# A change to a kernel

A Trainium2 kernel in Tile for eight cores. Each change is traced through the code before it is run; then its result is given, and at the end why.

## The inputs

From the reference program:

~~~python
kernel_name = 'mk_cond_seq_d1_seqx_r2_88543b'
~~~

The reference program's inputs, by name, type and shape, before any split over the cores:

~~~text
x: bfloat16 [4, 1024, 512]
cond_1024: bfloat16 [4, 512]
L0_cond_ln_g: bfloat16 [512]
L0_cond_ln_b: bfloat16 [512]
L0_cond_Wg: bfloat16 [512, 512]
L0_cond_bg: bfloat16 [512]
L0_cond_Wb: bfloat16 [512, 512]
L0_cond_bb: bfloat16 [512]
L0_cond_Wqkv: bfloat16 [1536, 512]
L0_cond_bqkv: bfloat16 [1536]
L0_cond_Wp: bfloat16 [512, 512]
L0_cond_bp: bfloat16 [512]
L0_cond_W1: bfloat16 [2048, 512]
L0_cond_b1: bfloat16 [2048]
L0_cond_W2: bfloat16 [512, 2048]
L0_cond_b2: bfloat16 [512]
~~~

## The kernel

This version passes the check below. Lines that stand in the diff are not repeated here, as marked.

~~~python
import concourse.bass as bass
import concourse.tile as tile
from concourse import mybir
from concourse.libnrt import (
    PhysicalAddress,
    get_dma_mask_from_physical,
    logical_to_physical_core_id,
)
from concourse.masks import make_identity
BF = mybir.dt.bfloat16
F32 = mybir.dt.float32
ACTF = mybir.ActivationFunctionType
# ... lines 13 to 21 stand in the diff
        "cond_1024": (("core_a", "core_b"), None),
    }
def _peer(arm, rank):
    lg = arm.logical - arm.logical % 8 + rank
    phys = logical_to_physical_core_id(lg, arm.node_id_4)
    pa = PhysicalAddress.from_phys(phys, node_id=arm.node_id_4)
    mask = get_dma_mask_from_physical(arm.pa.phys, phys)
# ... lines 29 to 37 stand in the diff
        tc.sbuf_pool(name="work", bufs=2) as wp,
        tc.psum_pool(name="ps_s", bufs=2) as ps_s,
# ... lines 40 to 315 stand in the diff
~~~

## The check

Each version is built for the chip and then run in the instruction-level simulator with its race detector on. The run must end, and the outputs must be finite and agree with the reference within bounds. A version can fail by a data race, a semaphore race, a deadlock, NaN or inf, wrong values, a read of memory that it has not written, or a refusal by the build. The simulator fills memory that was never written with NaN and refuses most reads of bytes that still belong to an earlier tile. Tile gives a tile its slot at its first write; tiles of one tag take their slots in the order in which the code first writes them, while other ready work may be reordered; a deadlock over slots is found when the kernel is built.

## Change 1, to the kernel above

~~~diff
--- before.py
+++ after.py
@@ -13,9 +13,12 @@
 ALU = mybir.AluOpType
 POOL = mybir.EngineType.Pool
 SP = mybir.EngineType.SP
+PE = mybir.EngineType.PE
+ACT = mybir.EngineType.Activation
+DVE = mybir.EngineType.DVE
 EPS = 1e-5
 SHIFT = 64.0
-QTILES = ((0, 3), (3, 1))
+INV = 1.0 / 512.0 ** 0.5
 def input_shard_spec():
     return {
         "x": (("core_a", "core_b"), "hbm", None),
@@ -29,9 +32,6 @@
     return pa.pnc, pa.rid, mask
 def kernel(tc, ins, outs):
     nc = tc.nc
-    x, cond = ins["x"], ins["cond_1024"]
-    out = outs[0]
-    W = lambda n: ins["L0_cond_" + n]
     with (
         tc.sbuf_pool(name="const", bufs=1) as cp,
         tc.sbuf_pool(name="pbuf", bufs=6) as pp,
@@ -40,276 +40,440 @@
         tc.psum_pool(name="ps_o", bufs=1) as ps_o,
         tc.psum_pool(name="ps_m", bufs=1) as ps_m,
     ):
-        KV = [cp.tile([128, 512 + 4 * 132], BF, name=f"kv{g}") for g in range(4)]
-        KVr = [cp.tile([128, 512 + 4 * 132], BF, name=f"kvr{g}") for g in range(4)]
-        rx = [cp.tile([128, 7, 512], BF, name=f"rx{t}") for t in range(4)]
-        yt = [cp.tile([128, 512], BF, name=f"y{t}") for t in range(4)]
+        k = _Kernel()
+        k.tc, k.nc, k.ins, k.out = tc, nc, ins, outs[0]
+        k.cp, k.pp, k.wp, k.ps_s, k.ps_o, k.ps_m = cp, pp, wp, ps_s, ps_o, ps_m
+        k.KV = [[cp.tile([128, 512 + 4 * 132], BF, name=f"kv{s}{g}") for g in range(4)] for s in range(2)]
+        k.rx = [cp.tile([128, 7, 512], BF, name=f"rx{t}") for t in range(3)]
+        k.rx3 = [cp.tile([128, 7, 256], BF, name=f"rx3{t}") for t in range(2)]
+        k.y = [cp.tile([128, 512], BF, name=f"y{t}") for t in range(3)]
+        k.y3 = [cp.tile([128, 256], BF, name=f"y3{t}") for t in range(2)]
         with tc.collective(
             replica_groups=[list(range(8))],
-            shared_outs=[t[:] for t in KVr] + [t[:] for t in rx],
-            sems=8,
+            shared_outs=[t[:] for t in k.KV[1] + k.rx + k.rx3],
+            sems=9,
         ) as cc:
-            _body(tc, ins, out, cc, cp, pp, wp, ps_s, ps_o, ps_m, KV, KVr, rx, yt)
-def _body(tc, ins, out, cc, cp, pp, wp, ps_s, ps_o, ps_m, KV, KVr, rx, yt):
-    nc = tc.nc
-    x, cond = ins["x"], ins["cond_1024"]
-    W = lambda n: ins["L0_cond_" + n]
-    wg = cp.tile([128, 4, 512], BF, name="wg")
-    wb = cp.tile([128, 4, 512], BF, name="wb")
-    wp_n = cp.tile([128, 4, 512], BF, name="wp_n")
-    wq_n = cp.tile([128, 4, 3, 512], BF, name="wq_n")
-    xs = cp.tile([128, 4, 512], BF, name="xs")
-    condb = cp.tile([128, 512], BF, name="condb")
-    vecs = cp.tile([4, 4 * 128 + 384], BF, name="vecs")
-    bpb = cp.tile([128, 512], BF, name="bpb")
-    xr = x[0, :, :].rearrange("(t p) d -> p t d", p=128)
-    wqr = W("Wqkv")[:, :].rearrange("(t p c) d -> p t c d", t=4, c=3)
-    nat = lambda n: W(n)[:, :].rearrange("(t p) d -> p t d", p=128)
-    nc.sync.dma_start(out=condb[:], in_=cond[0:1, :].partition_broadcast(128) if hasattr(cond[0:1, :], "partition_broadcast") else cond[0:1, :].to_broadcast([128, 512]))
-    nc.scalar.dma_start(out=wg[:], in_=nat("Wg"))
-    nc.sync.dma_start(out=xs[:, 0:2, :], in_=xr[:, 0:2, :])
-    nc.sync.dma_start(out=xs[:, 2:4, :], in_=xr[:, 2:4, :])
-    nc.scalar.dma_start(out=wq_n[:, 0, :, :], in_=wqr[:, 0, :, :])
-    for i, n in enumerate(("ln_g", "ln_b", "bg", "bb")):
-        nc.gpsimd.dma_start(out=vecs[:, i * 128:(i + 1) * 128], in_=W(n)[:].rearrange("(t p) -> t p", t=4))
-    nc.gpsimd.dma_start(out=vecs[:, 512:896], in_=W("bqkv")[:].rearrange("(t p) -> t p", t=4))
-    nc.sync.dma_start(out=wb[:], in_=nat("Wb"))
-    for g in range(1, 4):
-        nc.sync.dma_start(out=wq_n[:, g, :, :], in_=wqr[:, g, :, :])
-    nc.sync.dma_start(out=wp_n[:], in_=nat("Wp"))
-    bp1 = W("bp")[:].rearrange("(o d) -> o d", o=1)
-    nc.sync.dma_start(out=bpb[:], in_=bp1.partition_broadcast(128) if hasattr(bp1, "partition_broadcast") else bp1.to_broadcast([128, 512]))
-    ident = cp.tile([128, 128], BF, name="ident")
-    make_identity(nc, ident[:])
-    ident4 = ident[0:4, 0:4]
-    identf = cp.tile([128, 128], F32, name="identf")
-    nc.gpsimd.tensor_copy(out=identf[:], in_=ident[:])
-    onesf = cp.tile([128, 128], F32, name="onesf")
-    nc.gpsimd.memset(onesf[:], 1.0)
-    for g in range(4):
-        vv = KV[g][:, 512:].rearrange("p (t h e) -> p t h e", t=4, h=4)
-        nc.gpsimd.memset(vv[:, :, :, 32:33], 1.0)
-    vps = ps_m.tile([128, 1024], BF, name="vps", tag="m")
-    for i in range(4):
-        nc.tensor.transpose(vps[:, i * 4:(i + 1) * 4], vecs[:, i * 128:(i + 1) * 128], ident4)
-    bq3 = vecs[:, 512:896].rearrange("t (p c) -> t p c", c=3)
-    for c in range(3):
-        nc.tensor.transpose(vps[:, 16 + c * 4:20 + c * 4], bq3[:, :, c], ident4)
-    vT = cp.tile([128, 28], F32, name="vT")
-    nc.vector.tensor_copy(out=vT[:], in_=vps[:, 0:28])
-    lng, lnb, bg, bb = (vT[:, i * 4:(i + 1) * 4] for i in range(4))
-    bq, bv = vT[:, 16:20], vT[:, 24:28]
-    gam = cp.tile([128, 4], F32, name="gam")
-    bet = cp.tile([128, 4], F32, name="bet")
-    for src, dst in ((wg, gam), (wb, bet)):
-        for t in range(4):
-            junk = wp.tile([128, 512], BF, name="junk")
-            nc.vector.scalar_tensor_tensor(
-                out=junk[:], in0=src[:, t, :], scalar=1.0, in1=condb[:],
-                op0=ALU.mult, op1=ALU.mult, accum_out=dst[:, t:t + 1])
-    A = cp.tile([128, 4], F32, name="A")
-    C = cp.tile([128, 4], F32, name="C")
-    Cb = cp.tile([128, 4], BF, name="Cb")
-    nc.vector.tensor_add(out=gam[:], in0=gam[:], in1=bg)
-    nc.vector.tensor_mul(out=A[:], in0=gam[:], in1=lng)
-    nc.vector.tensor_add(out=bet[:], in0=bet[:], in1=bb)
-    nc.vector.tensor_mul(out=C[:], in0=gam[:], in1=lnb)
-    nc.vector.tensor_add(out=C[:], in0=C[:], in1=bet[:])
-    nc.vector.tensor_copy(out=Cb[:], in_=C[:])
-    epst = cp.tile([128, 1], F32, name="epst")
-    nc.vector.memset(epst[:], EPS)
-    mv = cp.tile([128, 4, 2], F32, name="mv")
-    for t in range(4):
-        st = wp.tile([128, 6], F32, name="st")
-        nc.vector.bn_stats(out=st[:], in_=xs[:, t, :])
-        nc.vector.bn_aggr(out=mv[:, t, :], in_=st[:])
-    lnv = cp.tile([128, 4], F32, name="lnv")
-    rstd = cp.tile([128, 4], F32, name="rstd")
-    nc.scalar.activation(lnv[:], mv[:, :, 1], ACTF.Ln, bias=epst[:])
-    nc.scalar.activation(rstd[:], lnv[:], ACTF.Exp, scale=-0.5)
-    xh = cp.tile([128, 4, 512], BF, name="xh")
-    for t in range(4):
-        nc.vector.tensor_scalar(out=xh[:, t, :], in0=xs[:, t, :], scalar1=mv[:, t, 0:1],
-                                scalar2=rstd[:, t:t + 1], op0=ALU.subtract, op1=ALU.mult)
-    hT = cp.tile([128, 4, 512], BF, name="hT")
-    for k in range(4):
-        tp = ps_s.tile([128, 3072], BF, name="tp", tag="s")
-        for t in range(4):
-            nc.tensor.transpose(tp[:, t * 128:(t + 1) * 128], xh[:, t, k * 128:(k + 1) * 128], ident[:])
-        nc.vector.tensor_scalar(out=hT[:, k, :], in0=tp[:, 0:512], scalar1=A[:, k:k + 1],
-                                scalar2=None, op0=ALU.mult)
-    wT = cp.tile([128, 4, 3, 4, 128], BF, name="wT")
-    qT = cp.tile([128, 4, 512], BF, name="qT")
-    qb = cp.tile([128, 4], F32, name="qb")
-    vb = cp.tile([128, 4], F32, name="vb")
-    def make_wT(g):
+            k.cc = cc
+            with tc.manual_schedule(engines={PE, ACT, DVE, POOL}):
+                k.head()
+                k.main()
+class _Kernel:
+    def W(self, n):
+        return self.ins["L0_cond_" + n]
+    def head(self):
+        tc, nc, cp, wp = self.tc, self.nc, self.cp, self.wp
+        W = self.W
+        x, cond = self.ins["x"], self.ins["cond_1024"]
+        wg = cp.tile([128, 4, 512], BF, name="wg")
+        wb = cp.tile([128, 4, 512], BF, name="wb")
+        wp_n = self.wp_n = cp.tile([128, 4, 512], BF, name="wp_n")
+        wq_n = self.wq_n = cp.tile([128, 4, 3, 512], BF, name="wq_n")
+        xs = self.xs = cp.tile([128, 4, 512], BF, name="xs")
+        condb = cp.tile([128, 512], BF, name="condb")
+        vecs = cp.tile([4, 4 * 128 + 384], BF, name="vecs")
+        bpb = self.bpb = cp.tile([128, 512], BF, name="bpb")
+        xr = x[0, :, :].rearrange("(t p) d -> p t d", p=128)
+        wqr = W("Wqkv")[:, :].rearrange("(t p c) d -> p t c d", t=4, c=3)
+        nat = lambda n: W(n)[:, :].rearrange("(t p) d -> p t d", p=128)
+        v4 = lambda n: W(n)[:].rearrange("(t p) -> t p", t=4)
+        nc.scalar.dma_start(out=condb[:], in_=cond[0:1, :].partition_broadcast(128))
+        nc.scalar.dma_start(out=wg[:], in_=nat("Wg"))
+        nc.scalar.dma_start(out=wq_n[:, 0, :, :], in_=wqr[:, 0, :, :])
+        nc.sync.dma_start(out=xs[:, 0:2, :], in_=xr[:, 0:2, :])
+        nc.sync.dma_start(out=xs[:, 2:4, :], in_=xr[:, 2:4, :])
+        for i, n in enumerate(("ln_g", "bg", "ln_b", "bb")):
+            nc.sync.dma_start(out=vecs[:, i * 128:(i + 1) * 128], in_=v4(n))
+        nc.sync.dma_start(out=vecs[:, 512:896], in_=v4("bqkv"))
+        nc.sync.dma_start(out=wb[:], in_=nat("Wb"))
+        for g in range(1, 4):
+            nc.sync.dma_start(out=wq_n[:, g, :, :], in_=wqr[:, g, :, :])
+        nc.sync.dma_start(out=wp_n[:], in_=nat("Wp"))
+        nc.sync.dma_start(out=bpb[:], in_=W("bp")[:].rearrange("(o d) -> o d", o=1).partition_broadcast(128))
+        zer = cp.tile([128, 512], BF, name="zer")
+        nc.vector.memset(zer[:], 0.0)
+        ident = self.ident = cp.tile([128, 128], BF, name="ident")
+        make_identity(nc, ident[:])
+        ident4 = ident[0:4, 0:4]
+        ones1 = self.ones1 = cp.tile([1, 128], BF, name="ones1")
+        nc.vector.memset(ones1[:], 1.0)
+        epst = cp.tile([128, 1], F32, name="epst")
+        nc.vector.memset(epst[:], EPS)
+        for g in range(4):
+            vv = self.KV[0][g][:, 512:].rearrange("p (t h e) -> p t h e", t=4, h=4)
+            nc.vector.memset(vv[:, :, :, 32:33], 1.0)
+        warm = cp.tile([128, 1], F32, name="warm")
+        nc.scalar.activation(warm[:], epst[:], ACTF.Exp)
+        wps = self.ps_o.tile([128, 512], F32, name="wps", tag="o")
+        def busy(n):
+            for _ in range(n):
+                nc.tensor.matmul(wps[:], lhsT=zer[:, 0:128], rhs=zer[:], start=True, stop=True, skip_group_check=True)
+        wT = self.wT = cp.tile([128, 4, 3, 4, 128], BF, name="wT")
+        hT = self.hT = cp.tile([128, 4, 512], BF, name="hT")
+        self.qT = cp.tile([128, 4, 512], BF, name="qT")
+        self.qb = cp.tile([128, 4], F32, name="qb")
+        self.vb = cp.tile([128, 4], F32, name="vb")
+        gam = cp.tile([128, 4], F32, name="gam")
+        bet = cp.tile([128, 4], F32, name="bet")
+        A = self.A = cp.tile([128, 4], F32, name="A")
+        C = self.C = cp.tile([128, 4], F32, name="C")
+        Cb = self.Cb = cp.tile([128, 4], BF, name="Cb")
+        mv = cp.tile([128, 4, 2], F32, name="mv")
+        rstd = cp.tile([128, 4], F32, name="rstd")
+        xh = cp.tile([128, 4, 512], BF, name="xh")
+        gm = cp.tile([128, 8, 512], BF, name="gm")
+        vT = cp.tile([128, 28], F32, name="vT")
+        lng, bg, lnb, bb = (vT[:, i * 4:(i + 1) * 4] for i in range(4))
+        self.bq, self.bv = vT[:, 16:20], vT[:, 24:28]
+        def accum(i, src, dst):
+            jk = wp.tile([128, 512], BF, name="jk", tag="jk")
+            nc.scalar.activation(jk[:], src, ACTF.Copy, accum_out=dst)
+        tw = self.ps_s.tile([128, 3, 1024], BF, name="tw", tag="s")
+        busy(8)
+        for c in (1, 0, 2):
+            for k in range(4):
+                nc.tensor.transpose(tw[:, c, k * 128:(k + 1) * 128], wq_n[:, 0, c, k * 128:(k + 1) * 128], ident[:])
+        vps = self.ps_m.tile([128, 1024], BF, name="vps", tag="m")
+        for i in range(4):
+            nc.tensor.transpose(vps[:, i * 4:(i + 1) * 4], vecs[:, i * 128:(i + 1) * 128], ident4)
+        bq3 = vecs[:, 512:896].rearrange("t (p c) -> t p c", c=3)
         for c in range(3):
-            tp = ps_m.tile([128, 1024], BF, name="wtp", tag="m")
+            nc.tensor.transpose(vps[:, 16 + c * 4:20 + c * 4], bq3[:, :, c], ident4)
+        busy(5)
+        for t in (0, 1):
+            nc.gpsimd.tensor_mul(out=gm[:, t, :], in0=wg[:, t, :], in1=condb[:])
+        for t in range(4):
+            st = wp.tile([128, 6], F32, name="st", tag="st")
+            nc.vector.bn_stats(out=st[:], in_=xs[:, t, :])
+            nc.vector.bn_aggr(out=mv[:, t, :], in_=st[:])
+        nc.gpsimd.tensor_scalar(out=rstd[:], in0=mv[:, :, 1], scalar1=EPS, scalar2=-0.5, op0=ALU.add, op1=ALU.pow)
+        for t in (2, 3):
+            nc.vector.tensor_mul(out=gm[:, t, :], in0=wg[:, t, :], in1=condb[:])
+        nc.vector.tensor_copy(out=vT[:], in_=vps[:, 0:28])
+        for t in range(4):
+            nc.gpsimd.tensor_mul(out=gm[:, 4 + t, :], in0=wb[:, t, :], in1=condb[:])
+        accum(0, gm[:, 0, :], gam[:, 0:1])
+        nc.scalar.activation(wT[:, 0, 1, :, :], tw[:, 1, 0:512], ACTF.Copy)
+        accum(1, gm[:, 1, :], gam[:, 1:2])
+        nc.scalar.activation(wT[:, 0, 0, :, :], tw[:, 0, 0:512], ACTF.Copy)
+        accum(2, gm[:, 2, :], gam[:, 2:3])
+        accum(3, gm[:, 3, :], gam[:, 3:4])
+        nc.scalar.activation(wT[:, 0, 2, :, :], tw[:, 2, 0:512], ACTF.Copy)
+        for t in range(4):
+            nc.vector.tensor_scalar(out=xh[:, t, :], in0=xs[:, t, :], scalar1=mv[:, t, 0:1],
+                                    scalar2=rstd[:, t:t + 1], op0=ALU.subtract, op1=ALU.mult)
+            if t == 2:
+                nc.vector.tensor_add(out=gam[:], in0=gam[:], in1=bg)
+                nc.vector.tensor_mul(out=A[:], in0=gam[:], in1=lng)
+        th = self.ps_s.tile([128, 3, 2, 512], BF, name="th", tag="s")
+        for t in range(4):
             for k in range(4):
-                nc.tensor.transpose(tp[:, k * 128:(k + 1) * 128], wq_n[:, g, c, k * 128:(k + 1) * 128], ident[:])
-            nc.vector.tensor_copy(out=wT[:, g, c, :, :], in_=tp[:, 0:512])
-    def project(g):
-        bps = ps_m.tile([128, 512], F32, name="bps", tag="m")
+                nc.tensor.transpose(th[:, k // 2, k % 2, t * 128:(t + 1) * 128], xh[:, t, k * 128:(k + 1) * 128], ident[:])
+        for k in range(4):
+            if k % 2 == 0:
+                nc.vector.tensor_scalar(out=hT[:, k, :], in0=th[:, k // 2, k % 2, :], scalar1=A[:, k:k + 1],
+                                        scalar2=None, op0=ALU.mult)
+            else:
+                nc.scalar.activation(hT[:, k, :], th[:, k // 2, k % 2, :], ACTF.Copy, scale=A[:, k:k + 1])
+        tv = self.ps_m.tile([128, 2, 512], BF, name="tv", tag="m")
+        for i, c in enumerate((1, 0)):
+            for k in range(4):
+                nc.tensor.transpose(tv[:, i, k * 128:(k + 1) * 128], wq_n[:, 1, c, k * 128:(k + 1) * 128], ident[:])
+        pj = self.ps_s.tile([128, 3, 512], F32, name="pj0", tag="s")
+        for k in range(4):
+            nc.tensor.matmul(pj[:, 0, :], lhsT=wT[:, 0, 1, k, :], rhs=hT[:, k, :], start=(k == 0), stop=(k == 3))
+        for t in range(4):
+            accum(4 + t, gm[:, 4 + t, :], bet[:, t:t + 1])
+        nc.vector.tensor_copy(out=self.KV[0][0][:, 0:512], in_=pj[:, 0, :])
+        for k in range(4):
+            nc.tensor.matmul(pj[:, 1, :], lhsT=wT[:, 0, 0, k, :], rhs=hT[:, k, :], start=(k == 0), stop=(k == 3))
+        nc.vector.tensor_add(out=bet[:], in0=bet[:], in1=bb)
+        nc.vector.tensor_mul(out=C[:], in0=gam[:], in1=lnb)
+        nc.vector.tensor_add(out=C[:], in0=C[:], in1=bet[:])
+        nc.vector.tensor_copy(out=Cb[:], in_=C[:])
+        for i, c in enumerate((1, 0)):
+            nc.scalar.activation(wT[:, 1, c, :, :], tv[:, i, :], ACTF.Copy)
+        b = self.ps_o.tile([128, 512], F32, name="b0", tag="o")
+        self.bias_mm(0, b)
+        nc.vector.tensor_scalar(out=self.qT[:, 0, :], in0=pj[:, 1, :], scalar1=self.qb[:, 0:1], scalar2=None, op0=ALU.add)
+        for t in range(4):
+            for k in range(4):
+                nc.tensor.matmul(pj[:, 2, t * 128:(t + 1) * 128], lhsT=hT[:, k, t * 128:(t + 1) * 128],
+                                 rhs=wT[:, 0, 2, k, :], start=(t == 0 and k == 0), stop=(k == 3), skip_group_check=True)
+        self.v_evac(0, pj[:, 2, :])
+        scr = nc.dram_tensor("ac_scr", [2, 512], F32)
+        self.Abc = cp.tile([128, 512], F32, name="Abc")
+        self.Cbc = cp.tile([128, 512], F32, name="Cbc")
+        for i, (v, dst) in enumerate(((A, self.Abc), (C, self.Cbc))):
+            nc.sync.dma_start(out=scr[i, :].rearrange("(k p) -> p k", p=128), in_=v[:])
+            nc.sync.dma_start(out=dst[:], in_=scr[i:i + 1, :].partition_broadcast(128))
+    def bias_mm(self, g, b):
+        nc = self.nc
         for i, c in enumerate((0, 2)):
             for k in range(4):
-                nc.tensor.matmul(bps[:, i:i + 1], lhsT=wT[:, g, c, k, :], rhs=Cb[:, k:k + 1],
+                nc.tensor.matmul(b[:, i:i + 1], lhsT=self.wT[:, g, c, k, :], rhs=self.Cb[:, k:k + 1],
                                  start=(i == 0 and k == 0), stop=(k == 3), skip_group_check=True)
-        nc.vector.tensor_add(out=qb[:, g:g + 1], in0=bps[:, 0:1], in1=bq[:, g:g + 1])
-        nc.vector.tensor_add(out=vb[:, g:g + 1], in0=bps[:, 1:2], in1=bv[:, g:g + 1])
-        for c in (1, 0):
-            pj = ps_m.tile([128, 512], F32, name="pj", tag="m")
-            for k in range(4):
-                nc.tensor.matmul(pj[:], lhsT=wT[:, g, c, k, :], rhs=hT[:, k, :], start=(k == 0), stop=(k == 3))
-            if c == 0:
-                nc.vector.tensor_scalar(out=qT[:, g, :], in0=pj[:], scalar1=qb[:, g:g + 1], scalar2=None, op0=ALU.add)
+        nc.vector.tensor_add(out=self.qb[:, g:g + 1], in0=b[:, 0:1], in1=self.bq[:, g:g + 1])
+        nc.vector.tensor_scalar(out=self.vb[:, g:g + 1], in0=b[:, 1:2], scalar1=self.bv[:, g:g + 1], scalar2=INV,
+                                op0=ALU.add, op1=ALU.mult)
+    def v_evac(self, g, ps):
+        nc, cc = self.nc, self.cc
+        vv = self.KV[0][g][:, 512:].rearrange("p (t h e) -> p t h e", t=4, h=4)
+        nc.vector.tensor_copy(out=vv[:, :, :, 0:32], in_=ps.rearrange("p (t h e) -> p t h e", t=4, h=4))
+        for arm in self.tc.SwitchCoreId([POOL]):
+            pid, rid, mask = _peer(arm, (arm.logical % 8) ^ 1)
+            cc.remote_dma(self.KV[1][g][:], self.KV[0][g][:], remote_sem=cc.sems[g], pid=pid, routing_id=rid,
+                          dma_engine_mask=mask)
+        cc.wait_inc(cc.sems[g], 16, acquire=[self.KV[1][g][:]])
+    def wT_piece(self, g, c):
+        nc = self.nc
+        m = self.ps_m.tile([128, 1024], BF, name="wtp", tag="m")
+        for k in range(4):
+            nc.tensor.transpose(m[:, k * 128:(k + 1) * 128], self.wq_n[:, g, c, k * 128:(k + 1) * 128], self.ident[:])
+        nc.vector.tensor_copy(out=self.wT[:, g, c, :, :], in_=m[:, 0:512])
+    def wpT_piece(self, c):
+        nc = self.nc
+        m = self.ps_m.tile([128, 1024], BF, name="wptp", tag="m")
+        for d in range(4):
+            nc.tensor.transpose(m[:, d * 128:(d + 1) * 128], self.wp_n[:, d, c * 128:(c + 1) * 128], self.ident[:])
+        nc.vector.tensor_copy(out=self.wpT[:, c, :], in_=m[:, 0:512])
+    def bias_piece(self, g):
+        self.bias_mm(g, self.ps_m.tile([128, 512], F32, name="bps", tag="m"))
+    def proj_pieces(self, g, c):
+        nc, st = self.nc, {}
+        def piece(k):
+            if k == 0:
+                st["m"] = self.ps_m.tile([128, 512], F32, name="pj", tag="m")
+            m = st["m"]
+            if c < 2:
+                nc.tensor.matmul(m[:], lhsT=self.wT[:, g, c, k, :], rhs=self.hT[:, k, :], start=(k == 0), stop=(k == 3))
             else:
-                nc.vector.tensor_copy(out=KV[g][:, 0:512], in_=pj[:])
-        pv = ps_m.tile([128, 512], F32, name="pvj", tag="m")
-        for t in range(4):
-            for k in range(4):
-                nc.tensor.matmul(pv[:, t * 128:(t + 1) * 128], lhsT=hT[:, k, t * 128:(t + 1) * 128],
-                                 rhs=wT[:, g, 2, k, :], start=(t == 0 and k == 0), stop=(k == 3), skip_group_check=True)
-        vv = KV[g][:, 512:].rearrange("p (t h e) -> p t h e", t=4, h=4)
-        nc.vector.tensor_copy(out=vv[:, :, :, 0:32], in_=pv[:].rearrange("p (t h e) -> p t h e", t=4, h=4))
-        for arm in tc.SwitchCoreId([POOL]):
-            pid, rid, mask = _peer(arm, (arm.logical % 8) ^ 1)
-            cc.remote_dma(KVr[g][:], KV[g][:], remote_sem=cc.sems[g], pid=pid, routing_id=rid, dma_engine_mask=mask)
-        cc.wait_inc(cc.sems[g], 16, acquire=[KVr[g][:]])
-    o_sb = cp.tile([128, 4, 512], BF, name="o_sb")
-    INV = 1.0 / (512.0 ** 0.5)
-    def fills(ph, g):
-        q0, nq = QTILES[ph]
-        per = 4 // nq if nq < 3 else 1
-        res = []
-        for src in (0, 1):
-            for k0 in range(0, 4, per):
-                for h in range(4):
-                    res.append((g, h, [(src, k0 + i) for i in range(per)]))
-        return res
-    def attention(ph, groups, hook=None):
-        q0, nq = QTILES[ph]
-        wid = nq * 128
-        seq = [f for g in groups for f in fills(ph, g)]
-        opsum = {}
-        first = {}
-        left = {g: sum(len(f[2]) for f in seq if f[0] == g) * nq for g in groups}
-        for i in range(0, len(seq), 3):
-            sl = seq[i:i + 3]
-            s = ps_s.tile([128, 3, 512], F32, name="s", tag="s")
-            for b, (g, h, units) in enumerate(sl):
-                for j, (src, kt) in enumerate(units):
-                    kk = (KV, KVr)[src][g]
-                    nc.tensor.matmul(
-                        s[:, b, j * wid:(j + 1) * wid],
-                        lhsT=kk[32 * h:32 * h + 32, kt * 128:(kt + 1) * 128],
-                        rhs=qT[32 * h:32 * h + 32, g, q0 * 128:q0 * 128 + wid],
-                        start=True, stop=True, tile_position=(32 * h, 0), skip_group_check=True)
-            n = len(sl)
-            used = len(sl[0][2]) * wid
-            p = pp.tile([128, 3, 512], BF, name="p", tag="p")
-            nc.scalar.activation(p[:, 0:n, 0:used], s[:, 0:n, 0:used], ACTF.Exp, bias=nshift[:])
-            for b, (g, h, units) in enumerate(sl):
-                if g not in opsum:
-                    opsum[g] = ps_o.tile([128, 512], F32, name="o", tag="o")
-                    first[g] = True
-                o = opsum[g]
-                for j, (src, kt) in enumerate(units):
-                    kk = (KV, KVr)[src][g]
-                    vv = kk[:, 512:].rearrange("p (t h e) -> p t h e", t=4, h=4)
-                    for q in range(nq):
-                        left[g] -= 1
-                        nc.tensor.matmul(
-                            o[:, q * 132 + h * 33:q * 132 + h * 33 + 33],
-                            lhsT=p[:, b, j * wid + q * 128:j * wid + (q + 1) * 128],
-                            rhs=vv[:, kt, h, :],
-                            start=first[g], stop=(left[g] == 0), skip_group_check=True)
-                        first[g] = False
-                if left[g] == 0:
-                    ov = o[:, 0:nq * 132].rearrange("p (q h e) -> p q h e", q=nq, h=4)
-                    rc = wp.tile([128, 3, 4, 1], F32, name="rc")
-                    nc.vector.reciprocal(out=rc[:, 0:nq], in_=ov[:, :, :, 32:33])
-                    for q in range(nq):
-                        nc.vector.scalar_tensor_tensor(
-                            out=o_sb[:, q0 + q, g * 128:(g + 1) * 128].rearrange("p (h e) -> p h e", h=4),
-                            in0=ov[:, q, :, 0:32], scalar=INV,
-                            in1=rc[:, q].to_broadcast([128, 4, 32]),
-                            op0=ALU.mult, op1=ALU.mult)
-    nshift = cp.tile([128, 1], F32, name="nshift")
-    nc.vector.memset(nshift[:], -SHIFT)
-    wpT = cp.tile([128, 4, 512], BF, name="wpT")
-    def make_wpT():
-        for c in range(4):
-            tp = ps_m.tile([128, 1024], BF, name="wptp", tag="m")
-            for d in range(4):
-                nc.tensor.transpose(tp[:, d * 128:(d + 1) * 128], wp_n[:, d, c * 128:(c + 1) * 128], ident[:])
-            nc.vector.tensor_copy(out=wpT[:, c, :], in_=tp[:, 0:512])
-    Abc = cp.tile([128, 512], F32, name="Abc")
-    Cbc = cp.tile([128, 512], F32, name="Cbc")
-    xb = cp.tile([128, 4, 512], F32, name="xb")
-    def make_tail_consts():
-        for v, dst in ((A, Abc), (C, Cbc)):
-            dps = ps_m.tile([128, 512], F32, name="dps", tag="m")
-            for k in range(4):
-                dg = wp.tile([128, 128], F32, name="dg")
-                nc.gpsimd.tensor_scalar(out=dg[:], in0=identf[:], scalar1=v[:, k:k + 1], scalar2=0.0,
-                                        op0=ALU.mult, op1=ALU.add)
-                nc.tensor.matmul(dps[:, k * 128:(k + 1) * 128], lhsT=onesf[:], rhs=dg[:],
-                                 start=(k == 0), stop=True, skip_group_check=True)
-            nc.vector.tensor_copy(out=dst[:], in_=dps[:])
-        bps = ps_m.tile([128, 512], F32, name="bp_ps", tag="m")
-        for c in range(4):
-            vbb = wp.tile([128, 128], BF, name="vbb")
-            nc.gpsimd.tensor_scalar(out=vbb[:], in0=onesf[:], scalar1=vb[:, c:c + 1], scalar2=INV,
-                                    op0=ALU.mult, op1=ALU.mult)
-            nc.tensor.matmul(bps[:], lhsT=vbb[:], rhs=wpT[:, c, :], start=(c == 0), stop=(c == 3))
-        bpe = cp.tile([128, 512], F32, name="bpe")
-        nc.vector.tensor_add(out=bpe[:], in0=bps[:], in1=bpb[:])
-        for t in range(4):
-            nc.gpsimd.tensor_add(out=xb[:, t, :], in0=xs[:, t, :], in1=bpe[:])
-    def finish(t):
-        tp = ps_m.tile([128, 1024], BF, name="otp", tag="m")
-        for c in range(4):
-            nc.tensor.transpose(tp[:, c * 128:(c + 1) * 128], o_sb[:, t, c * 128:(c + 1) * 128], ident[:])
-        oT = wp.tile([128, 512], BF, name="oT")
-        nc.vector.tensor_copy(out=oT[:], in_=tp[:, 0:512])
-        pr = ps_m.tile([128, 512], F32, name="pr", tag="m")
-        for c in range(4):
-            nc.tensor.matmul(pr[:], lhsT=oT[:, c * 128:(c + 1) * 128], rhs=wpT[:, c, :], start=(c == 0), stop=(c == 3))
-        h1 = wp.tile([128, 512], F32, name="h1")
-        nc.vector.tensor_add(out=h1[:], in0=pr[:], in1=xb[:, t, :])
-        st = wp.tile([128, 6], F32, name="st2")
-        mv2 = wp.tile([128, 2], F32, name="mv2")
-        nc.vector.bn_stats(out=st[:], in_=h1[:])
+                for j in range(4):
+                    nc.tensor.matmul(m[:, k * 128:(k + 1) * 128], lhsT=self.hT[:, j, k * 128:(k + 1) * 128],
+                                     rhs=self.wT[:, g, 2, j, :], start=(k == 0 and j == 0), stop=(j == 3),
+                                     skip_group_check=True)
+            if k == 3:
+                if c == 0:
+                    nc.vector.tensor_scalar(out=self.qT[:, g, :], in0=m[:], scalar1=self.qb[:, g:g + 1],
+                                            scalar2=None, op0=ALU.add)
+                elif c == 1:
+                    nc.vector.tensor_copy(out=self.KV[0][g][:, 0:512], in_=m[:])
+                else:
+                    self.v_evac(g, m[:])
+        return [lambda k=k: piece(k) for k in range(4)]
+    def oT_piece(self, g):
+        nc = self.nc
+        m = self.ps_m.tile([128, 1024], BF, name="otp", tag="m")
+        for t in range(3):
+            nc.tensor.transpose(m[:, t * 128:(t + 1) * 128], self.o_sb[:, t, g * 128:(g + 1) * 128], self.ident[:])
+        nc.vector.tensor_scalar(out=self.oT[:, g, 0:384], in0=m[:, 0:384], scalar1=INV, scalar2=self.vb[:, g:g + 1],
+                                op0=ALU.mult, op1=ALU.add)
+    def out_pieces(self, t):
+        nc, wp, st = self.nc, self.wp, {}
+        def a(half):
+            if not half:
+                st["m"] = self.ps_m.tile([128, 512], F32, name="pr", tag="m")
+            for c in (0, 1) if not half else (2, 3):
+                nc.tensor.matmul(st["m"][:], lhsT=self.oT[:, c, t * 128:(t + 1) * 128], rhs=self.wpT[:, c, :],
+                                 start=(c == 0), stop=(c == 3))
+            if half:
+                h1 = wp.tile([128, 512], F32, name="h1", tag="h1")
+                nc.vector.tensor_add(out=h1[:], in0=st["m"][:], in1=self.xb[:, t, :])
+                self.norm2(h1[:], t)
+        return [lambda: a(0), lambda: a(1)]
+    def norm2(self, h1, t):
+        nc, wp = self.nc, self.wp
+        st = wp.tile([128, 6], F32, name="st2", tag="st2")
+        mv2 = wp.tile([128, 2], F32, name="mv2", tag="mv2")
+        r2 = wp.tile([128, 1], F32, name="r2", tag="r2")
+        u = wp.tile([128, 512], F32, name="u", tag="u")
+        hc = wp.tile([128, 512], F32, name="hc", tag="hc")
+        nc.vector.bn_stats(out=st[:], in_=h1)
         nc.vector.bn_aggr(out=mv2[:], in_=st[:])
-        l2 = wp.tile([128, 1], F32, name="l2")
-        r2 = wp.tile([128, 1], F32, name="r2")
-        nc.scalar.activation(l2[:], mv2[:, 1:2], ACTF.Ln, bias=epst[:])
-        nc.scalar.activation(r2[:], l2[:], ACTF.Exp, scale=-0.5)
-        u = wp.tile([128, 512], F32, name="u")
-        nc.vector.tensor_scalar(out=u[:], in0=h1[:], scalar1=mv2[:, 0:1], scalar2=r2[:], op0=ALU.subtract, op1=ALU.mult)
-        hc = wp.tile([128, 512], F32, name="hc")
-        nc.gpsimd.tensor_add(out=hc[:], in0=h1[:], in1=Cbc[:])
-        nc.vector.tensor_mul(out=u[:], in0=u[:], in1=Abc[:])
-        nc.vector.tensor_add(out=yt[t][:], in0=u[:], in1=hc[:])
-        nc.sync.dma_start(out=out[0, t * 128:(t + 1) * 128, :], in_=yt[t][:])
-        ov = out[:, :, :].rearrange("b (s t p) d -> p (b s) t d", s=2, t=4)
-        for arm in tc.SwitchCoreId([POOL, SP]):
+        nc.gpsimd.tensor_add(out=hc[:], in0=h1, in1=self.Cbc[:])
+        nc.gpsimd.tensor_scalar(out=r2[:], in0=mv2[:, 1:2], scalar1=EPS, scalar2=-0.5, op0=ALU.add, op1=ALU.pow)
+        nc.vector.scalar_tensor_tensor(out=u[:], in0=h1, scalar=mv2[:, 0:1], in1=self.Abc[:],
+                                       op0=ALU.subtract, op1=ALU.mult)
+        nc.vector.scalar_tensor_tensor(out=self.y[t][:], in0=u[:], scalar=r2[:], in1=hc[:], op0=ALU.mult, op1=ALU.add)
+        nc.sync.dma_start(out=self.out[0, t * 128:(t + 1) * 128, :], in_=self.y[t][:])
+        self.to_rank0([(self.rx[t], self.y[t], self.cc.sems[4 + t], t, slice(0, 512))])
+    def to_rank0(self, parts):
+        nc, cc = self.nc, self.cc
+        ov = self.out[:, :, :].rearrange("b (s t p) d -> p (b s) t d", s=2, t=4)
+        for arm in self.tc.SwitchCoreId([POOL, SP]):
             r = arm.logical % 8
             if r:
                 pid, rid, mask = _peer(arm, 0)
-                cc.remote_dma(rx[t][:, r - 1, :], yt[t][:], remote_sem=cc.sems[4 + t], pid=pid, routing_id=rid,
-                              dma_engine_mask=mask)
+                for rx, y, sem, t, cols in parts:
+                    cc.remote_dma(rx[:, r - 1, :], y[:], remote_sem=sem, pid=pid, routing_id=rid, dma_engine_mask=mask)
             else:
                 total = sum(_peer(arm, k)[2].bit_count() for k in range(1, 8))
-                cc.wait_inc(cc.sems[4 + t], total, acquire=[rx[t][:]])
-                nc.sync.dma_start(out=ov[:, 1:8, t, :], in_=rx[t][:])
-    for g in range(4):
-        make_wT(g)
-        project(g)
-    make_wpT()
-    make_tail_consts()
-    attention(0, range(4))
-    for t in range(3):
-        finish(t)
-    attention(1, range(4))
-    finish(3)
+                for rx, y, sem, t, cols in parts:
+                    cc.wait_inc(sem, total, acquire=[rx[:]])
+                    nc.sync.dma_start(out=ov[:, 1:8, t, cols], in_=rx[:])
+    def slots(self):
+        res = []
+        p0 = [(0, g, h, [(s, kt)]) for g in range(4) for s in (0, 1) for kt in range(4) for h in range(4)]
+        p1 = [(1, g, h, [(s, kt) for kt in range(4)]) for g in range(4) for s in (0, 1) for h in range(4)]
+        for p in (p0, p1):
+            res += [p[i:i + 3] for i in range(0, len(p), 3)]
+        return res
+    def qk(self, sl):
+        nc = self.nc
+        s = self.ps_s.tile([128, 3, 512], F32, name="s", tag="s")
+        wid = (384, 128)[sl[0][0]]
+        for b, (ph, g, h, units) in enumerate(sl):
+            for j, (src, kt) in enumerate(units):
+                nc.tensor.matmul(
+                    s[:, b, j * wid:(j + 1) * wid],
+                    lhsT=self.KV[src][g][32 * h:32 * h + 32, kt * 128:(kt + 1) * 128],
+                    rhs=self.qT[32 * h:32 * h + 32, g, 384 * ph:384 * ph + wid],
+                    start=True, stop=True, tile_position=(32 * h, 0), skip_group_check=True)
+        p = self.pp.tile([128, 3, 512], BF, name="p", tag="p")
+        n, used = len(sl), wid * len(sl[0][3])
+        nc.scalar.activation(p[:, 0:n, 0:used], s[:, 0:n, 0:used], ACTF.Exp, bias=-SHIFT)
+        return [(f, p, b) for b, f in enumerate(sl)]
+    def pv(self, f, p, b):
+        nc = self.nc
+        ph, g, h, units = f
+        nq = (3, 1)[ph]
+        key = (ph, g)
+        if key not in self.left:
+            self.left[key] = 32 * nq
+            if ph == 0 or g in (0, 3):
+                self.o = self.ps_o.tile([128, 512], F32, name="o", tag="o")
+                self.fresh = True
+        base = 0 if ph == 0 or g == 3 else g * 132
+        vv = lambda src: self.KV[src][g][:, 512:].rearrange("p (t h e) -> p t h e", t=4, h=4)
+        for j, (src, kt) in enumerate(units):
+            for q in range(nq):
+                self.left[key] -= 1
+                c0 = base + q * 132 + h * 33
+                nc.tensor.matmul(self.o[:, c0:c0 + 33],
+                                 lhsT=p[:, b, j * 128 * nq + q * 128:j * 128 * nq + (q + 1) * 128],
+                                 rhs=vv(src)[:, kt, h, :], start=self.fresh, stop=(self.left[key] == 0),
+                                 skip_group_check=True)
+                self.fresh = False
+        if self.left[key] == 0:
+            self.normalize(ph, g, base)
+            return True
+        return False
+    def normalize(self, ph, g, base):
+        nc, wp = self.nc, self.wp
+        q0, nq = ((0, 3), (3, 1))[ph]
+        oc = wp.tile([128, 3, 4, 33], F32, name="oc", tag="oc")
+        rc = self.rc[:, q0:q0 + nq, g, :, :]
+        osb = self.o_sb[:, q0:q0 + nq, g * 128:(g + 1) * 128].rearrange("p q (h e) -> p q h e", h=4)
+        ov = self.o[:, base:base + nq * 132].rearrange("p (q h e) -> p q h e", q=nq, h=4)
+        if ph == 0:
+            nc.vector.tensor_copy(out=oc[:, 0:nq], in_=ov)
+            nc.vector.reciprocal(out=rc, in_=oc[:, 0:nq, :, 32:33])
+            nc.gpsimd.tensor_mul(out=osb, in0=oc[:, 0:nq, :, 0:32], in1=rc.to_broadcast([128, nq, 4, 32]))
+        else:
+            nc.vector.reciprocal(out=rc, in_=ov[:, :, :, 32:33])
+            nc.vector.tensor_mul(out=osb, in0=ov[:, :, :, 0:32], in1=rc.to_broadcast([128, nq, 4, 32]))
+    def main(self):
+        nc, cp = self.nc, self.cp
+        self.left = {}
+        self.o_sb = cp.tile([128, 4, 512], BF, name="o_sb")
+        self.oT = cp.tile([128, 4, 512], BF, name="oT")
+        self.rc = cp.tile([128, 4, 4, 4, 1], F32, name="rc")
+        self.wpT = cp.tile([128, 4, 512], BF, name="wpT")
+        self.xb = cp.tile([128, 3, 512], F32, name="xb")
+        slots = self.slots()
+        n = len(slots)
+        at = {}
+        put = lambda i, f: at.setdefault(i, []).append(f)
+        run = [lambda: self.wT_piece(1, 2), lambda: self.bias_piece(1)]
+        for g in (1, 2, 3):
+            if g > 1:
+                run += [lambda g=g, c=c: self.wT_piece(g, c) for c in (1, 0, 2)]
+                run += [lambda g=g: self.bias_piece(g)]
+            for c in (1, 0, 2):
+                run += self.proj_pieces(g, c)
+        for i, f in enumerate(run):
+            put(i * 31 // len(run), f)
+        put(15, lambda: self.oT_piece(0))
+        put(26, lambda: self.oT_piece(1))
+        put(37, lambda: self.oT_piece(2))
+        for c in range(4):
+            put(32 + 2 * c, lambda c=c: self.wpT_piece(c))
+        def xb():
+            for t in range(3):
+                nc.gpsimd.tensor_add(out=self.xb[:, t, :], in0=self.xs[:, t, :], in1=self.bpb[:])
+        put(13, xb)
+        put(24, self.tail_rows)
+        put(47, lambda: self.oT_piece(3))
+        for t in range(3):
+            for j, f in enumerate(self.out_pieces(t)):
+                put(48 + 2 * t + j, f)
+        queue, hold = [], None
+        for i in range(n):
+            new = self.qk(slots[i])
+            hold = None
+            while queue and queue[0][3] <= i - 2:
+                f, p, b, _ = queue[0]
+                if hold is not None and f[:2] != hold:
+                    break
+                queue.pop(0)
+                if self.pv(f, p, b) and f[0] == 0:
+                    hold = f[:2]
+            queue += [(f, p, b, i) for f, p, b in new]
+            for fn in at.get(i, ()):
+                fn()
+        self.tail(queue)
+    def tail_rows(self):
+        nc, cp = self.nc, self.cp
+        r = cp.tile([1, 512], F32, name="bc_r")
+        self.bc_hi = cp.tile([1, 512], BF, name="bc_hi")
+        self.bc_lo = cp.tile([1, 512], BF, name="bc_lo")
+        nc.vector.tensor_add(out=r[:], in0=self.Cbc[0:1, :], in1=self.bpb[0:1, :])
+        nc.vector.tensor_copy(out=self.bc_hi[:], in_=r[:])
+        nc.vector.tensor_sub(out=self.bc_lo[:], in0=r[:], in1=self.bc_hi[:])
+    def tail(self, queue):
+        nc, wp = self.nc, self.wp
+        oT = self.oT
+        def tr(ps, g):
+            nc.tensor.transpose(ps, self.o_sb[:, 3, g * 128:(g + 1) * 128], self.ident[:])
+            nc.vector.tensor_scalar(out=oT[:, g, 384:512], in0=ps, scalar1=INV, scalar2=self.vb[:, g:g + 1],
+                                    op0=ALU.mult, op1=ALU.add)
+        def pr(ps, g):
+            nc.tensor.matmul(ps, lhsT=oT[:, g, 384:512], rhs=self.wpT[:, g, :], start=False, stop=(g == 3))
+        last = queue[-1][3]
+        while queue and queue[0][3] < last:
+            f, p, b, _ = queue.pop(0)
+            self.pv(f, p, b)
+        t3 = self.ps_s.tile([128, 3, 512], F32, name="t3", tag="s")
+        tb = self.ps_m.tile([128, 1024], BF, name="tb", tag="m")
+        ha, hb = t3[:, 0, :], t3[:, 1, :]
+        for g in range(3):
+            tr(tb[:, g * 128:(g + 1) * 128], g)
+        nc.tensor.matmul(ha, lhsT=self.ident[:], rhs=self.xs[:, 3, :], start=True, stop=False)
+        nc.tensor.matmul(hb, lhsT=self.ident[:], rhs=self.xs[:, 3, :], start=True, stop=False)
+        nc.tensor.matmul(ha, lhsT=self.ones1[:], rhs=self.bpb[0:1, :], start=False, stop=False)
+        nc.tensor.matmul(hb, lhsT=self.ones1[:], rhs=self.bc_hi[:], start=False, stop=False)
+        nc.tensor.matmul(hb, lhsT=self.ones1[:], rhs=self.bc_lo[:], start=False, stop=False)
+        while queue:
+            f, p, b, _ = queue.pop(0)
+            self.pv(f, p, b)
+        for g in range(3):
+            pr(ha, g)
+            pr(hb, g)
+        tr(tb[:, 384:512], 3)
+        pr(ha, 3)
+        pr(hb, 3)
+        st = wp.tile([128, 6], F32, name="st2", tag="st2")
+        mv2 = wp.tile([128, 2], F32, name="mv2", tag="mv2")
+        r2 = wp.tile([128, 1], F32, name="r2", tag="r2")
+        u = wp.tile([128, 512], F32, name="u", tag="u")
+        nc.vector.bn_stats(out=st[:], in_=ha)
+        nc.vector.bn_aggr(out=mv2[:], in_=st[:])
+        nc.gpsimd.tensor_scalar(out=r2[:], in0=mv2[:, 1:2], scalar1=EPS, scalar2=-0.5, op0=ALU.add, op1=ALU.pow)
+        nc.vector.scalar_tensor_tensor(out=u[:], in0=ha, scalar=mv2[:, 0:1], in1=self.Abc[:],
+                                       op0=ALU.subtract, op1=ALU.mult)
+        for j in range(2):
+            cs = slice(j * 256, (j + 1) * 256)
+            nc.vector.scalar_tensor_tensor(out=self.y3[j][:], in0=u[:, cs], scalar=r2[:], in1=hb[:, cs],
+                                           op0=ALU.mult, op1=ALU.add)
+            nc.sync.dma_start(out=self.out[0, 384:512, cs], in_=self.y3[j][:])
+        self.to_rank0([(self.rx3[j], self.y3[j], self.cc.sems[7 + j], 3, slice(j * 256, (j + 1) * 256))
+                       for j in range(2)])
~~~

### Trace

1. Hunks in order.
- Imports: adds PE, ACT, DVE and INV, drops QTILES.
- `kernel`: state moves to `_Kernel`; KV becomes two sets of four, rx has three tiles plus two half tiles rx3, y likewise; `sems=9`; the body runs under `tc.manual_schedule(engines={PE, ACT, DVE, POOL})`.
- `head`: loads, `busy` matmuls on wps (tag "o"), tw/th/pj0 (tag "s"), vps/tv (tag "m"), b0 (tag "o"), DRAM scratch `ac_scr`.
- Pieces: wT, wpT, bias, proj, oT and out, each with a tile of tag "m".
- Attention: `slots`, `qk`, `pv`, `normalize`, with `main` placing pieces at slots through `at`.
- `tail`: t3 (tag "s"), tb (tag "m"), y3 halves, semaphores 7 and 8.

2. PSUM space. ps_s has bufs=2 with three-bank tiles (`[128, 3, 512]` F32 is 6 KiB), so 6 banks. ps_o and ps_m have bufs=1 and tiles of 2 KiB, so one bank each. The total is 8 banks, which is all the Trainium skill's PSUM page gives a partition. th `[128, 3, 2, 512]` BF is also 6 KiB. Space holds, and tag "m" has exactly one slot.

3. Slots in `head`. Tag "s": tw, then th, then pj0, then the first s. pj0 needs tw's slot, and the last reader of tw, `wT[:, 0, 2, :, :], tw[:, 2, 0:512]`, is issued on ACT earlier in the code. Tag "m": vps is read by `tensor_copy(out=vT[:], in_=vps[:, 0:28])` before tv is written. Tag "o": the last `busy(5)` stands before b0. No tile here is used after the next tile of its tag is first written, and the first main-loop use of tag "m" comes after tv's copies into wT.

4. Semaphores. `v_evac` uses sems[g] for g = 0..3, `to_rank0` uses 4 + t for t = 0..2, the tail 7 and 8: nine distinct, matching `sems=9`. In each `v_evac` a core sends before `cc.wait_inc(cc.sems[g], 16, ...)`, and every core runs the same order, so the exchange has no cycle by itself.

5. Slot counts in `main`. p0 holds 4 x 2 x 4 x 4 = 128 fills, in threes 43 slots (0..42). p1 holds 32 fills, 11 slots (43..53). n = 54. Group 0 ends with fill 31 in slot 10, whose pv is run from slot 12 on. Thus `put(15, lambda: self.oT_piece(0))` reads an o_sb already written.

6. The run list. Two pieces first (indices 0, 1). For g=1, `proj_pieces` for c in (1, 0, 2) adds 12: indices 2..13. For g=2: three wT pieces 14..16, bias 17, c=1 at 18..21, c=0 at 22..25, c=2 at 26..29. For g=3: wT 30..32, bias 33, c=1 at 34..37, c=0 at 38..41, c=2 at 42..45. The length is 46, so piece i goes to slot i*31//46.

7. Is a projection ever open when another piece takes tag "m"? Inside `proj_pieces` the tile is made at k == 0 and stored in `st["m"]`; pieces 1, 2 and 3 write the same tile and k == 3 reads it. Within the run list itself, pieces of one projection are consecutive, so nothing from that list comes between. The other users are placed by separate `put` calls.

8. Slot 15. Index 22: 682//46 = 14. Index 23: 713//46 = 15. Index 24: 744//46 = 16. So at[15] is run piece 23, then `oT_piece(0)`, because it is appended later. Piece 23 is k=1 of g=2, c=0. Pieces k=2 (24) and k=3 (25: 775//46 = 16) come at slot 16. `oT_piece(0)` therefore stands in the middle of an open projection.

9. What that requires. `oT_piece` does `m = self.ps_m.tile([128, 1024], BF, name="otp", tag="m")` and first writes it with `nc.tensor.transpose(m[:, t * 128:...])`. The sole slot belongs to pj until its last accessors: the matmuls of k=2 and k=3 and the DVE `tensor_scalar(out=self.qT[:, g, :], in0=m[:], ...)`. Those matmuls are PE instructions that the code writes after the transposes.

10. Can PE be reordered so the projection finishes first? The default scheduler may let ready work pass a blocked instruction. Here PE is in `engines={PE, ACT, DVE, POOL}` of `tc.manual_schedule`, whose evident meaning is that those engines keep code order. Then the otp transpose waits for pj's release, and the release waits for matmuls queued behind the transpose. That cycle does not depend on timing, and a slot deadlock is found when the kernel is built.

11. Slot 26 as a second case. Index 39: 1209//46 = 26; index 40: 1240//46 = 26; index 41: 1271//46 = 27. Index 40 is k=2 of g=3, c=0, and k=3 comes at slot 27. `put(26, lambda: self.oT_piece(1))` falls between them. The same cycle recurs, so the first is not an isolated slip of counting.

12. Later placements. oT_piece(2) at 37 follows run's last slot, 45*31//46 = 30. wpT pieces at 32, 34, 36, 38 each finish within one call. `out_pieces(t)` puts a(0) at 48 + 2t and a(1) at 49 + 2t, with no other tag "m" user between; oT_piece(3) is at 47. These places close.

13. DRAM scratch. `scr` is written by `dma_start(out=scr[i, :]...)` and read by the next `dma_start(out=dst[:], in_=scr[i:i + 1, :]...)`, both on the SP queue. The Trainium skill's DMA page says two DMAs through one queue are not ordered without the completion semaphore. Whether the dependency tracking covers a raw `nc.dram_tensor` is not shown; this remains a possible race, met only in a run.

14. Operand legality. GpSimd ops read wg, mv, oc, h1 and Cbc, all SBUF; phase 1 `normalize`, which reads PSUM, uses DVE. `bias=-SHIFT` on `activation` replaces the nshift tile by an immediate; the ScalarE page allows immediates, while the builder's own handling is not shown. `scalar_tensor_tensor` with ha or hb has a single PSUM tensor input.

15. Tail. hb gets the identity matmul with `start=True`, then bc_hi, bc_lo and four `pr`; ha is the same with bpb, each in its own bank of t3. bn_stats reads ha after g=3. tb is written after out_pieces(2) at slot 53 has ended. Nothing further is found.

16. Weighing. The slot cycle at slot 15 is certain on the printed order and arises at build, before the possible scratch race could show. The remaining doubt is whether manual scheduling holds PE strictly to code order or the builder rejects it under another name. The forecast is a deadlock over the single slot of tag "m".

Verdict before the run: it deadlocks (chance of passing: 9 in 100).

### Result

The version was refused by the build.

~~~text
AssertionError: tensor_scalar on nc.gpsimd: op0=add and op1=pow must each be one of bypass, add, subtract, mult, max, min, is_equal, is_gt, is_ge, is_le, is_lt, the Pool engine's TENSOR_SCALAR op set (neuron-cc: NCC_IXCG966 "Instruction engine check failed (Pool)"; a bit-vector op pair is a Vector-engine-only form there, NCC_IBIR766). not_equal and the bit-vector ops run on nc.vector.tensor_scalar; divide, pow, mod and abs_max on neither engine's tensor_scalar
~~~

## Trying a fix

The message refuses `op0=add and op1=pow` on `nc.gpsimd`: pow is outside Pool's listed set, and neither engine's `tensor_scalar` takes it. The change wrote this pair in `head` for `rstd`, and again for `r2` in `norm2` and `tail`. All three need (variance + EPS) to the power -0.5. ACT can supply it by Ln with bias `epst`, then Exp with scale -0.5, as the earlier kernel did. The refusal also hid the slot cycle of steps 8 to 11: `oT_piece` at slots 15 and 26 takes the only "m" slot inside an open projection. Run pieces 25 and 41 close those projections at slots 16 and 27, so the two calls move there; groups 0 and 1 are normalized by then.

~~~diff
--- before.py
+++ after.py
@@ -97,5 +97,5 @@
         ones1 = self.ones1 = cp.tile([1, 128], BF, name="ones1")
         nc.vector.memset(ones1[:], 1.0)
-        epst = cp.tile([128, 1], F32, name="epst")
+        epst = self.epst = cp.tile([128, 1], F32, name="epst")
         nc.vector.memset(epst[:], EPS)
         for g in range(4):
@@ -146,5 +146,6 @@
             nc.vector.bn_stats(out=st[:], in_=xs[:, t, :])
             nc.vector.bn_aggr(out=mv[:, t, :], in_=st[:])
-        nc.gpsimd.tensor_scalar(out=rstd[:], in0=mv[:, :, 1], scalar1=EPS, scalar2=-0.5, op0=ALU.add, op1=ALU.pow)
+        nc.scalar.activation(rstd[:], mv[:, :, 1], ACTF.Ln, bias=epst[:])
+        nc.scalar.activation(rstd[:], rstd[:], ACTF.Exp, scale=-0.5)
         for t in (2, 3):
             nc.vector.tensor_mul(out=gm[:, t, :], in0=wg[:, t, :], in1=condb[:])
@@ -291,5 +292,6 @@
         nc.vector.bn_aggr(out=mv2[:], in_=st[:])
         nc.gpsimd.tensor_add(out=hc[:], in0=h1, in1=self.Cbc[:])
-        nc.gpsimd.tensor_scalar(out=r2[:], in0=mv2[:, 1:2], scalar1=EPS, scalar2=-0.5, op0=ALU.add, op1=ALU.pow)
+        nc.scalar.activation(r2[:], mv2[:, 1:2], ACTF.Ln, bias=self.epst[:])
+        nc.scalar.activation(r2[:], r2[:], ACTF.Exp, scale=-0.5)
         nc.vector.scalar_tensor_tensor(out=u[:], in0=h1, scalar=mv2[:, 0:1], in1=self.Abc[:],
                                        op0=ALU.subtract, op1=ALU.mult)
@@ -393,6 +395,6 @@
         for i, f in enumerate(run):
             put(i * 31 // len(run), f)
-        put(15, lambda: self.oT_piece(0))
-        put(26, lambda: self.oT_piece(1))
+        put(16, lambda: self.oT_piece(0))
+        put(27, lambda: self.oT_piece(1))
         put(37, lambda: self.oT_piece(2))
         for c in range(4):
@@ -468,5 +470,6 @@
         nc.vector.bn_stats(out=st[:], in_=ha)
         nc.vector.bn_aggr(out=mv2[:], in_=st[:])
-        nc.gpsimd.tensor_scalar(out=r2[:], in0=mv2[:, 1:2], scalar1=EPS, scalar2=-0.5, op0=ALU.add, op1=ALU.pow)
+        nc.scalar.activation(r2[:], mv2[:, 1:2], ACTF.Ln, bias=self.epst[:])
+        nc.scalar.activation(r2[:], r2[:], ACTF.Exp, scale=-0.5)
         nc.vector.scalar_tensor_tensor(out=u[:], in0=ha, scalar=mv2[:, 0:1], in1=self.Abc[:],
                                        op0=ALU.subtract, op1=ALU.mult)
~~~

No pow remains, and the Ln and Exp pair computes the same factor without a new tile. Every ACT input is produced by earlier code, so manual order closes no cycle. At slots 16 and 27 the projection's reader stands before `oT_piece`, which frees the one "m" slot. Hidden risks remain: the immediate `bias=-SHIFT`, tracking of the raw DRAM scratch, and the switch arms under manual scheduling. They keep the chance moderate. Chance of passing: 62 in 100.

The patched version passed the check.

The run confirms that the build accepts the Ln and Exp form and that the outputs agree with the reference; nothing was run on a chip. For the check, the patch cures the refusal. It gives up keeping this arithmetic on GpSimd: ACT now runs two more activations at each of the three sites. The moves to slots 16 and 27 were not tested alone, so the pass does not prove that they were needed.

## Why change 1 failed

The message supplies the deciding rule: both ops of a Pool `tensor_scalar` must be in a fixed list, and the power op is not in it. The message names no line; the `rstd` call is likely the one reported, because `k.head()` is traced before `k.main()`. The kernel before the change was protected because it took both values from `ACTF.Ln` and `ACTF.Exp`.

On a chip. The build refuses this version, so no program exists and nothing reaches a chip.

The trace in hindsight. Step 14 went wrong. It settled the GpSimd calls with "all SBUF", testing memory only; the ops were never read, though `op1=ALU.pow` was printed at three places on Pool. The first of them, in `head`, would most likely end the build before `main` places any piece, and the ranking in step 16 falls with it.

Step 16 also calls the slot cycle certain, although step 10 only infers what manual scheduling does. The text before the patch also treats the cycle as a fact that the refusal hid. No run shows a deadlock. The slot numbers of steps 8 and 11 recount correctly, and the patched version no longer has that interleaving, but no run kept it with the power op gone. The cycle therefore stays a well-founded suspicion.

The scratch race of step 13 did not show: the `ac_scr` lines stand unchanged in the patched version, which passed with the race detector on. The immediate `bias=-SHIFT`, which step 14 left open, passed as well.

To carry over. When a change moves arithmetic to a GpSimd `tensor_scalar`, check `op0` and `op1` against that engine's op set as well as the operands' memory. Do so before ranking any fault that arises later in the build.
